# A change to a kernel

A Trainium2 kernel in raw Bass. Each change is traced through the code before it is run; then its result is given, and at the end why.

## The inputs

From the reference program:

~~~python
kernel_name = 'mk_gnn_resnorm_d2_gnn_r8_17d0fb'
~~~

The reference program's inputs, by name, type and shape:

~~~text
x: float32 [12500, 128]
src: int32 [400000]
dst: int32 [400000]
edge_attr_64: float32 [400000, 64]
edge_weight: float32 [400000]
L0_gnn_W_self1: float32 [128, 150]
L0_gnn_W_neigh1: float32 [128, 150]
L0_gnn_b1: float32 [150]
L0_gnn_W_self2: float32 [150, 128]
L0_gnn_W_neigh2: float32 [150, 128]
L0_gnn_b2: float32 [128]
L1_gnn_We1: float32 [64, 128]
L1_gnn_be1: float32 [128]
L1_gnn_We2: float32 [128, 128]
L1_gnn_be2: float32 [128]
L1_gnn_Wt: float32 [1, 128]
L1_gnn_bt: float32 [128]
L1_gnn_Wn1: float32 [256, 128]
L1_gnn_bn1: float32 [128]
L1_gnn_Wn2: float32 [128, 128]
L1_gnn_bn2: float32 [128]
~~~

## The kernel

This version passes the check below. Parts that the changes do not touch are left out, as marked.

~~~python
from contextlib import ExitStack
import concourse.bass as bass
from concourse import mybir
FP32 = mybir.dt.float32
BF16 = mybir.dt.bfloat16
I32 = mybir.dt.int32
ALU = mybir.AluOpType
ACT = mybir.ActivationFunctionType
AX = mybir.AxisListType
ds = bass.ds
P = 128
TILES = 5
GROUP = TILES * P
UNROLL = 5
WIN = 64
# ... lines 16 to 23 stand in the diff
class Names:
    pass
def wait_for(eng, sem, count):
    if isinstance(count, int) and count < 1:
        return
    eng.wait_ge(sem, count)
def copy_rows(eng, out, in_, sem):
    for a, b in ((0, 112), (112, SUB)):
        eng.dma_start(out[a:b], in_[a:b]).then_inc(sem, 16)
def edge_sweep(eng, step, total, unroll, lag, peel=2):
    for i in range(peel):
        for q in range(unroll):
            step(i, q)
    with eng.Fori(peel, total // unroll) as i:
        for q in range(unroll):
            step(i, q)
# ... lines 40 to 46 stand in the diff
        return None
    return n, i, q - lag
def node_sweep(eng, step, total, lag=0):
# ... lines 50 to 57 left out
def block_before(n, slot, turn, lag, total):
    m = n - lag
    if isinstance(m, int):
        return (m, m % 2, m // 2) if 0 <= m < total else None
    if lag % 2 == 0:
        return m, slot, turn - lag // 2
# ... lines 64 to 75 stand in the diff
    span_all = sb("span_all", [P, m.NG], FP32)
    widest = sb("widest", [P, 1], FP32)
    is_slow, is_fast = sb("is_slow", [P, 1], FP32), sb("is_fast", [P, 1], FP32)
    passes_f, again_f, most = (sb(n, [1, 1], FP32) for n in ("passes_f", "again_f", "most"))
    falls = sb("falls", [1, m.NG - 1], FP32)
# ... lines 81 to 150 stand in the diff
            nc.gpsimd.memset(t.identity[:], 0.0).then_inc(pool_chain, 1)
            pool.wait_ge(pool_chain, 1)
            nc.gpsimd.affine_select(out=t.identity[:], in_=t.identity[:], compare_op=ALU.not_equal, fill=1.0,
# ... lines 154 to 160 stand in the diff
            nc.gpsimd.memset(t.sums[:], 0.0).then_inc(ones_ready, 1)
        @block.vector
        def _(dve):
            done = [0]
            def then(ins):
                done[0] += 1
                ins.then_inc(chain, 1)
                dve.wait_ge(chain, done[0])
            dve.wait_ge(iota_ready, 2)
            then(nc.vector.tensor_copy(every_f[:], every_i[:]))
# ... lines 171 to 179 stand in the diff
            by_group = dst_f.rearrange("q (k e) -> q k e", e=GROUP)
# ... lines 181 to 198 stand in the diff
            then(nc.vector.tensor_scalar(is_fast[:], widest[:], float(WIN), None, ALU.is_lt))
            then(nc.vector.tensor_scalar(t.window_step[:], is_slow[:], float(WIN), None, ALU.mult))
            then(nc.vector.memset(start_f[:, m.PIECES - 1:m.PIECES], float(m.N - PIECE)))
# ... lines 202 to 219 left out
        @block.tensor
        def _(pe):
            pe.wait_ge(ones_ready, 2)
# ... lines 223 to 237 stand in the diff
    def then(ins):
        done[0] += 1
        ins.then_inc(chain, 1)
        dve.wait_ge(chain, done[0])
# ... lines 242 to 246 left out
    nc.vector.tensor_copy(t.base_int[:], t.base_next[0:1, :]).then_inc(base_ready, 1)
    dve.wait_ge(base_ready, 1)
def one_hot(nc, t, hot, g, slot):
    return nc.vector.tensor_tensor(
        hot[:, slot],
        t.iota_ps[:, 0:WIN].unsqueeze(1).to_broadcast([P, TILES, WIN]),
        t.rel[:, ds(g, 1), :].rearrange("p o j -> p (o j)").unsqueeze(2).to_broadcast([P, TILES, WIN]), ALU.is_equal)
def gather_groups(nc, pool, m, table, idx, rows, idx_loaded, sums_ready, gathers_started, rows_arrived):
    def step(i, q):
        g = i * UNROLL + q
        wait_for(pool, sums_ready, g - UNROLL + 1)
        pool.wait_ge(idx_loaded, g + 1)
        pool.sem_inc(gathers_started, 1)
# ... lines 260 to 270 stand in the diff
    for s in sems:
        nc.gpsimd.sem_clear(s)
    nc.all_engine_barrier()
# ... lines 274 to 278 left out
def pieces_alone(nc, m, t, side):
# ... lines 280 to 285 left out
    with nc.Block() as block:
        @block.sync
        def _(sp):
# ... lines 289 to 293 left out
            sp.wait_ge(side.stored, side.count * m.PIECES)
        @block.tensor
        def _(pe):
            every_piece(pe, side.tensor)
        @block.scalar
        def _(act):
            every_piece(act, side.scalar)
        @block.vector
        def _(dve):
            every_piece(dve, lambda dve, k, q: side.vector(dve, k, q, t.every_start))
        @block.gpsimd
        def _(pool):
            pool.wait_ge(side.stored, side.count * m.PIECES)
    clear_counts(nc, side.sems)
# ... lines 308 to 325 left out
    z, own = sb("piece_z", [P, PARTS, P], FP32), sb("piece_own", [P, PARTS, P], FP32)
    p_x, p_h, p_out = (pb(n, [P, 512], FP32) for n in ("piece_p_x", "piece_p_h", "piece_p_out"))
    p_hA, p_hB = p_h[:, 0:PIECE], p_h[0:HB, PIECE:2 * PIECE]
    x_in, flipped, copied, chain = sem("x_in"), sem("x_flipped"), sem("x_copied"), sem("inv_chain")
# ... lines 330 to 337 left out
        first = piece_start(sp, m, starts, k)
# ... lines 339 to 386 left out
    side = Names()
    side.load, side.store, side.tensor, side.scalar, side.vector = load, store, tensor, scalar, vector
    side.stored, side.count = stored, 32
    side.sems = [x_in, flipped, copied, chain, mean_ready, h_summed, h_ready, out_summed, out_ready, storing, stored]
    return side
def second_nodes(nc, m, d, t, sb, pb, sem):
    own, u, normed = (sb(n, [P, PARTS, P], FP32) for n in ("piece_own", "piece_u", "piece_normed"))
    inv, mean = sb("piece_inv", [P, PIECE], FP32), sb("piece_mean", [P, PIECE], FP32)
    stats, moments = sb("piece_stats", [P, PARTS, 6], FP32), sb("piece_moments", [P, PARTS, 2], FP32)
    std, scale = sb("piece_std", [P, PARTS], FP32), sb("piece_scale", [P, PARTS], FP32)
    x1T = sb("piece_x1T", [P, PIECE], FP32)
    rest, y = sb("piece_rest", [P, PARTS, P], FP32), sb("piece_y", [P, PARTS, P], FP32)
    degrees = sb("piece_degrees", [1, PIECE], FP32)
    p_mean, p_x1, p_y, p_bias = (pb(n, [P, 512], FP32) for n in ("piece_p_mean", "piece_p_x1", "piece_p_y", "piece_p_bias"))
    own_in, chain, mean_ready, mean_flipped = sem("own_in"), sem("inv_chain"), sem("mean_ready"), sem("mean_flipped")
# ... lines 402 to 413 left out
        first = piece_start(sp, m, starts, k)
# ... lines 415 to 455 left out
    def vector(dve, k, q, starts):
        if q == 2:
            wait_for(dve, bias_summed, k)
            nc.vector.tensor_copy(degrees[:], t.degree[0:1, ds(piece_start(dve, m, starts, k), PIECE)])
            take_mean(nc, dve, m, t, k, starts, inv, mean, chain, mean_flipped).then_inc(mean_ready, 1)
            dve.wait_ge(mean_ready, k + 1)
        if q == 5:
# ... lines 463 to 465 left out
            nc.vector.tensor_tensor(u[:].rearrange("p j f -> p (j f)"), p_mean[:, 0:PIECE],
                                    own[:].rearrange("p j f -> p (j f)"), ALU.add).then_inc(u_ready, 1)
            dve.wait_ge(u_ready, k + 1)
            for j in range(PARTS):
                last = nc.vector.bn_stats(stats[:, j, :], u[:, j, :])
            last.then_inc(stats_ready, 1)
            dve.wait_ge(stats_ready, k + 1)
            dve.sem_inc(aggregate_started, 1)
            for j in range(PARTS):
                last = nc.vector.bn_aggr(moments[:, j, :], stats[:, j, :])
            last.then_inc(moments_ready, 1)
        if q == 6:
            dve.wait_ge(std_ready, k + 1)
            nc.vector.reciprocal(scale[:], std[:]).then_inc(scale_ready, 1)
# ... lines 480 to 482 left out
            for j in range(PARTS):
                last = nc.vector.tensor_scalar(normed[:, j, :], u[:, j, :], moments[:, j, 0:1], scale[:, j:j + 1],
                                               ALU.subtract, ALU.mult)
            last.then_inc(normed_ready, 1)
        if q == 7:
# ... lines 488 to 490 left out
            nc.vector.scalar_tensor_tensor(rest[:].rearrange("p j f -> p (j f)"), normed[:].rearrange("p j f -> p (j f)"),
                                           2.0, p_bias[:, 0:PIECE], ALU.mult, ALU.add).then_inc(rest_ready, 1)
    side = Names()
    side.load, side.store, side.tensor, side.scalar, side.vector = load, store, tensor, scalar, vector
    side.stored, side.count = stored, 32
    side.sems = [own_in, chain, mean_ready, mean_flipped, u_ready, stats_ready, aggregate_started, moments_ready, std_ready,
                 scale_ready, normed_ready, bias_summed, rest_ready, x1_flipped, x1_copied, y_summed, y_ready, storing, stored]
    return side
def sum_neighbours(nc, m, d, t, table, count_degrees, nodes_step, sb, pb, sem):
    side = nodes_step(nc, m, d, t, sb, pb, sem)
# ... lines 501 to 513 stand in the diff
            def _(pool):
                gather_groups(nc, pool, m, table, idx, rows, idx_loaded, sums_ready, gathers_started, rows_arrived)
            @block.scalar
            def _(act):
# ... lines 518 to 527 stand in the diff
            def _(dve):
                set_windows(nc, dve, m, t, chain, base_ready)
                def step(i, q):
                    now = item(i, q, 0, UNROLL, m.NG)
                    if now:
# ... lines 533 to 538 stand in the diff
                        base = dve.value_load(t.base_int[0:1, ds(g, 1)], min_val=0, max_val=m.N)
                        wait_for(dve, window_added, g)
                        dve.wait_ge(sums_ready, g + 1)
# ... lines 542 to 544 left out
                        nc.vector.tensor_tensor(t.sums[:, w], t.sums[:, w], win[bank[slot]][:, 0:WIN],
                                                ALU.add).then_inc(window_added, 1)
                    if q == 2:
                        dve.wait_ge(window_added, min(i * UNROLL + 1, m.NG) if isinstance(i, int) else i * UNROLL + 1)
# ... lines 549 to 551 left out
            def _(pe):
                def step(i, q):
                    now = item(i, q, 0, UNROLL, m.NG)
                    if now:
# ... lines 556 to 570 stand in the diff
            @block.sync
            def _(sp):
                side.load(sp, 0, t.piece_start)
# ... lines 574 to 579 left out
                sp.wait_ge(side.stored, side.count * m.PIECES)
        clear_counts(nc, sems, gathered=True)
# ... lines 582 to 595 left out
def clear_sums(nc, m, t, tiles, sb, pb, sem):
    width = m.N + WIN
    cuts = [0, width // 3, 2 * width // 3, width]
    with nc.Block() as block:
        @block.vector
        def _(dve):
# ... lines 602 to 605 left out
        def _(pool):
# ... lines 607 to 616 left out
def third_nodes(nc, m, d, t, sb, pb, sem):
    rest, u, normed = (sb(n, [SUB, 2, NJ, P], FP32) for n in ("rest", "u", "normed"))
    stats, moments = sb("stats", [SUB, 2, NJ, 6], FP32), sb("moments", [SUB, 2, NJ, 2], FP32)
    std, scale, shift = (sb(n, [SUB, 2, NJ], FP32) for n in ("std", "scale", "shift"))
# ... lines 621 to 628 left out
    HALF = NJ // 2
    def flat(ap):
        return ap.rearrange("p j f -> p (j f)")
    with nc.Block() as block:
# ... lines 633 to 669 left out
        def _(pe):
            def step(n, slot, turn):
                pe.wait_ge(total_ready, n + 1)
                wait_for(pe, u_ready, n - 1)
                for j in range(NJ):
                    last = nc.tensor.matmul(p_out[slot][0:SUB, j * P:(j + 1) * P], by_sub(total[:, slot])[:, j, :],
                                            t.Wm2[:], start=True, stop=True)
                last.then_inc(out_summed, 1)
            node_sweep(pe, step, m.NB)
        @block.vector
        def _(dve):
            def step(n, slot, turn):
                now = block_before(n, slot, turn, 0, m.NB)
# ... lines 683 to 691 left out
                if late:
                    b, s, use = late
                    dve.wait_ge(std_ready, b + 1)
                    nc.vector.reciprocal(scale[:, s, :], std[:, s, :]).then_inc(scale_ready, 1)
                    dve.wait_ge(scale_ready, b + 1)
                    wait_for(dve, stored[s], use * 32)
                    nc.vector.scalar_tensor_tensor(shift[:, s, :], moments[:, s, :, 0], -1.0, scale[:, s, :],
                                                   ALU.mult, ALU.mult).then_inc(shift_ready, 1)
                    for j in range(HALF):
                        last = nc.vector.tensor_scalar(normed[:, s, j, :], u[:, s, j, :], moments[:, s, j, 0:1],
                                                       scale[:, s, j:j + 1], ALU.subtract, ALU.mult)
                    last.then_inc(first_normed, 1)
                if now:
                    b, s, use = now
                    dve.wait_ge(u_ready, b + 1)
                    for j in range(NJ):
                        last = nc.vector.bn_stats(stats[:, s, j, :], u[:, s, j, :])
                    last.then_inc(stats_ready, 1)
                    dve.wait_ge(stats_ready, b + 1)
                    dve.sem_inc(aggregates_started, 1)
                    for j in range(NJ):
                        last = nc.vector.bn_aggr(moments[:, s, j, :], stats[:, s, j, :])
# ... lines 714 to 760 stand in the diff
            def _(pool):
                gather_groups(nc, pool, m, d["y"], idx, rows, idx_loaded, sums_ready, gathers_started, rows_arrived)
            @block.sync
# ... lines 764 to 894 stand in the diff
    m.PIECES = m.NG // UNROLL
# ... lines 896 to 903 stand in the diff
            with ExitStack() as part:
                sems = []
                def sem(name):
                    sems.append(part.enter_context(nc.semaphore(tag + name)))
                    return sems[-1]
                build(*args, lambda n, s, dt: part.enter_context(nc.sbuf_tensor(tag + n, s, dt)),
                      lambda n, s, dt: part.enter_context(nc.psum_tensor(tag + n, s, dt)), sem)
                clear_counts(nc, sems)
        def sb(name, shape, dt):
            return whole.enter_context(nc.sbuf_tensor(name, shape, dt))
        t = Names()
        t.rel = sb("rel", [P, m.NG, TILES], FP32)
        t.src_idx = sb("src_idx", [P, m.NG, TILES], I32)
        t.fast_base, t.base_now, t.base_next = (sb(n, [P, m.NG], FP32) for n in ("fast_base", "base_now", "base_next"))
        t.base_int = sb("base_int", [1, m.NG], I32)
        t.piece_start, t.every_start = sb("piece_start", [1, m.PIECES], I32), sb("every_start", [1, m.PIECES], I32)
# ... lines 920 to 935 stand in the diff
        run("load_", load_and_index, nc, m, d, t)
        with nc.sbuf_tensor("degree", [P, m.N + WIN], FP32) as t.degree:
# ... lines 938 to 940 left out
            run("sum_z_", sum_neighbours, nc, m, d, t, d["z"], False, second_nodes)
            run("clear_y_", clear_sums, nc, m, t, [t.sums])
# ... lines 943 to 949 stand in the diff
    "L1_gnn_Wt": "Wt", "L1_gnn_bt": "bt", "L1_gnn_Wn1": "Wm1", "L1_gnn_bn1": "bm1",
    "L1_gnn_Wn2": "Wm2", "L1_gnn_bn2": "bm2",
}
def kernel(**inputs):
    import numpy as np
    import concourse.bacc as bacc
# ... lines 956 to 963 stand in the diff
    d["out"] = nc.dram_tensor("out", list(inputs["x"].shape), FP32, kind="ExternalOutput").ap()
    gnn(nc, d)
    got = run_bass_kernel_spmd(nc, [arrays], core_ids=[0])
    return got.results[0]["out"]
~~~

## The check

Each version is built for the chip and then run in the instruction-level simulator with its race detector on. The run must end, and the outputs must be finite and agree with the reference within bounds. A version can fail by a data race, a semaphore race, a deadlock, NaN or inf, wrong values, a read of memory that it has not written, or a refusal by the build. The simulator fills memory that was never written with NaN and refuses most reads of bytes that still belong to an earlier tile. The race detector takes semaphore waits and drains, with what follows from them, as order. Queue order serves between TensorE's matmuls and transposes, except in the row-tile case below; on another engine it does not order a compute instruction's write after an earlier compute instruction's read, whatever the distance. It also counts as data races, when nothing orders them, two engines on one PSUM bank and 32-partition quadrant, reads included; two matmuls from different row tiles of one tiling mode into one bank and quadrant; and two Pool instructions in which different Q7 cores both read or both write the same 16 partitions, the cores being counted from each operand's start partition. A wait on an engine's compute instruction covers its earlier compute instructions. Most reads of SBUF or PSUM bytes last written under another tensor's name are refused, padding included.

## Change 1, to the kernel above

~~~diff
--- before.py
+++ after.py
@@ -16,8 +16,8 @@
 BLOCK = 500
 SUB = 125
 NJ = BLOCK // SUB
-CHUNKS = 2 * UNROLL
-CHUNK_TILES = ((0, 3), (3, 5))
+HALF = GROUP // 2
+AHEAD = 3
 PARTS = 2
 PIECE = PARTS * P
 EPS = 1e-5
@@ -40,7 +40,7 @@
     for q in range(lag):
         step(total // unroll + q // unroll, q % unroll)
 def item(i, q, lag, unroll, total):
-    if q < lag:
+    while q < lag:
         i, q = i - 1, q + unroll
     n = i * unroll + q - lag
     if isinstance(n, int) and not 0 <= n < total:
@@ -64,12 +64,9 @@
     return m, 1 - slot, turn - (lag + 1) // 2 + slot
 def load_and_index(nc, m, d, t, sb, pb, sem):
     rows = m.E // SUB
-    dst_i, src_i = sb("dst_i", [SUB, rows], I32), sb("src_i", [SUB, rows], I32)
-    dst_f, src_f = dst_i[:].bitcast(FP32), src_i[:].bitcast(FP32)
-    rest = sb("rest", [SUB, rows], FP32)
-    parts = sb("parts", [SUB, 3, rows], BF16)
-    wt_row = sb("wt_row", [1, P], FP32)
-    wt_parts = sb("wt_parts", [1, 3, P], BF16)
+    dst_i = sb("dst_i", [SUB, rows], I32)
+    dst_f = dst_i[:].bitcast(FP32)
+    rel_i = t.rel[:].bitcast(I32)
     groups_row = rows // GROUP
     low = sb("low", [SUB, groups_row], FP32)
     span = sb("span", [SUB, groups_row], FP32)
@@ -81,70 +78,41 @@
     start_f, steps, every_f = (sb(n, [1, m.PIECES], FP32) for n in ("start_f", "steps", "every_f"))
     every_i = sb("every_i", [1, m.PIECES], I32)
     iota_i, iota_f = sb("iota_i", [1, WIN], I32), sb("iota_f", [1, WIN], FP32)
-    FLIPS = 4
-    flip = [pb(f"flip{n}", [P, 512], FP32) for n in range(FLIPS)]
-    dst_in, src_in, weight_in, params_in = sem("dst_in"), sem("src_in"), sem("weight_in"), sem("params_in")
+    dst_in, rel_in, src_in, params_in = sem("dst_in"), sem("rel_in"), sem("src_in"), sem("params_in")
     identity_ready, iota_ready, ones_ready = sem("identity_ready"), sem("iota_ready"), sem("ones_ready")
-    dst_float, src_float, iota_float = sem("dst_float"), sem("src_float"), sem("iota_float")
-    low_ready, part_cut, part_taken, wt_ready = sem("low_ready"), sem("part_cut"), sem("part_taken"), sem("wt_ready")
-    low_stored, parts_stored, wt_stored = sem("low_stored"), sem("parts_stored"), sem("wt_stored")
-    low_back, wt_back = sem("low_back"), sem("wt_back")
-    flipped, even_copied, odd_copied = sem("flipped"), sem("even_copied"), sem("odd_copied")
+    dst_float, rel_float, iota_float = sem("dst_float"), sem("rel_float"), sem("iota_float")
+    low_ready, low_stored, low_back = sem("low_ready"), sem("low_stored"), sem("low_back")
     chain, pool_chain, iota_spread = sem("chain"), sem("pool_chain"), sem("iota_spread")
-    flips = [(src, out, k, j) for src, out in ((src_f, t.src_idx), (dst_f, t.rel))
-             for k in range(groups_row) for j in range(TILES)]
-    def take_flip(copy, n):
-        _, out, k, j = flips[n]
-        return copy(out[:].rearrange("p (q k) j -> p q k j", k=groups_row)[:, :, k, j], flip[n % FLIPS][:, 0:SUB])
     with nc.Block() as block:
         @block.sync
         def _(sp):
-            copy_rows(sp, src_i, d["src"].rearrange("(q r) -> q r", q=SUB), src_in)
             copy_rows(sp, dst_i, d["dst"].rearrange("(q r) -> q r", q=SUB), dst_in)
-            copy_rows(sp, rest, d["edge_weight"].rearrange("(q r) -> q r", q=SUB), weight_in)
-            sp.dma_start(wt_row[:], d["Wt"]).then_inc(weight_in, 16)
+            sp.dma_start(rel_i, d["dst_tiles"].rearrange("p (g j) -> p g j", j=TILES)).then_inc(rel_in, 16)
+            sp.dma_start(t.src_idx[:], d["src_tiles"].rearrange("p (g j) -> p g j", j=TILES)).then_inc(src_in, 16)
             sp.wait_ge(low_ready, 1)
             sp.dma_start(d["low"].rearrange("(q k) -> q k", q=SUB), low[:]).then_inc(low_stored, 16)
             sp.dma_start(d["span"].rearrange("(q k) -> q k", q=SUB), span[:]).then_inc(low_stored, 16)
             sp.wait_ge(low_stored, 32)
             sp.dma_start(t.fast_base[:], d["low"].partition_broadcast(P)).then_inc(low_back, 16)
             sp.dma_start(span_all[:], d["span"].partition_broadcast(P)).then_inc(low_back, 16)
-            sp.wait_ge(wt_ready, 1)
-            sp.dma_start(d["wt_parts"].rearrange("(o c) f -> o c f", o=1), wt_parts[:]).then_inc(wt_stored, 16)
-            sp.wait_ge(wt_stored, 16)
-            for c in range(3):
-                sp.dma_start(t.Wt9[3 * c:3 * c + 3, :], d["wt_parts"]).then_inc(wt_back, 16)
-            for c in range(3):
-                sp.wait_ge(part_cut, c + 1)
-                copy_rows(sp, d["weight_parts"][c, :].rearrange("(q r) -> q r", q=SUB), parts[:, c, :], parts_stored)
-            sp.wait_ge(wt_back, 48)
             sp.wait_ge(low_back, 32)
-            sp.wait_ge(parts_stored, 96)
+            sp.wait_ge(src_in, 16)
         @block.scalar
         def _(act):
-            act.wait_ge(src_in, 32)
-            nc.scalar.copy(src_f, src_i[:]).then_inc(src_float, 1)
             loads = [
-                (t.We1[:], d["We1"]), (t.We2[:], d["We2"]), (t.Wm_x[:], d["Wm1"][0:P, :]), (t.Wm_e[:], d["Wm1"][P:2 * P, :]),
+                (t.We1[0:m.A, :], d["We1"]), (t.We1[m.A:2 * m.A, :], d["We1"]),
+                (t.We2[:], d["We2"]), (t.Wm_x[:], d["Wm1"][0:P, :]), (t.Wm_e[:], d["Wm1"][P:2 * P, :]),
                 (t.Wm2[:], d["Wm2"]), (t.Ws1[:], d["Ws1"]), (t.Wn1[:], d["Wn1"]),
                 (t.Wn2a[:], d["Wn2"][0:P, :]), (t.Wn2b[:], d["Wn2"][P:m.H, :]),
                 (t.Ws2a[:], d["Ws2"][0:P, :]), (t.Ws2b[:], d["Ws2"][P:m.H, :]),
                 (t.b1a[:], d["b1"][0:P].rearrange("(f o) -> f o", o=1)), (t.b1b[:], d["b1"][P:m.H].rearrange("(f o) -> f o", o=1)),
                 (t.be1[:], d["be1"].rearrange("(f o) -> f o", o=1)), (t.be2[:], d["be2"].rearrange("(f o) -> f o", o=1)),
-                (t.bt[:], d["bt"].rearrange("(f o) -> f o", o=1)),
+                (t.bt[:], d["bt"].rearrange("(f o) -> f o", o=1)), (t.Wt[:], d["Wt"].rearrange("o f -> f o")),
                 (t.b2[:], d["b2"].partition_broadcast(P)), (t.bm1[:], d["bm1"].partition_broadcast(P)),
                 (t.bm2[:], d["bm2"].partition_broadcast(P)),
             ]
             for out, in_ in loads:
                 act.dma_start(out, in_).then_inc(params_in, 16)
-            for n in range(0, len(flips), 2):
-                act.wait_ge(flipped, n + 1)
-                take_flip(nc.scalar.copy, n).then_inc(even_copied, 1)
-            act.wait_ge(weight_in, 48)
-            for c in range(3):
-                if c > 0:
-                    act.wait_ge(part_taken, c)
-                nc.scalar.copy(parts[:, c, :], rest[:]).then_inc(part_cut, 1)
             act.wait_ge(params_in, 16 * len(loads))
         @block.gpsimd
         def _(pool):
@@ -154,7 +122,7 @@
                                     base=0, pattern=[[-1, P]], channel_multiplier=1).then_inc(identity_ready, 1)
             nc.gpsimd.iota(iota_i[:], pattern=[[1, WIN]], base=0, channel_multiplier=0).then_inc(iota_ready, 1)
             nc.gpsimd.iota(every_i[:], pattern=[[PIECE, m.PIECES]], base=0, channel_multiplier=0).then_inc(iota_ready, 1)
-            nc.gpsimd.memset(t.ones[:], 1.0).then_inc(ones_ready, 1)
+            nc.gpsimd.memset(t.ones16[:], 1.0).then_inc(ones_ready, 1)
             nc.gpsimd.memset(t.ones_row[:], 1.0).then_inc(ones_ready, 1)
             nc.gpsimd.memset(t.eps[:], EPS).then_inc(ones_ready, 1)
             nc.gpsimd.memset(t.zeros[:], 0.0).then_inc(ones_ready, 1)
@@ -171,9 +139,6 @@
             then(nc.vector.tensor_scalar(every_f[:], every_f[:], float(m.N - PIECE), None, ALU.min))
             then(nc.vector.tensor_copy(t.every_start[:], every_f[:]))
             nc.vector.tensor_copy(iota_f[:], iota_i[:]).then_inc(iota_float, 1)
-            for n in range(1, len(flips) // 2, 2):
-                dve.wait_ge(flipped, n + 1)
-                take_flip(nc.vector.tensor_copy, n).then_inc(odd_copied, 1)
             dve.wait_ge(dst_in, 32)
             nc.vector.tensor_copy(dst_f, dst_i[:]).then_inc(dst_float, 1)
             dve.wait_ge(dst_float, 1)
@@ -181,18 +146,9 @@
             then(nc.vector.tensor_reduce(low[:], by_group, axis=AX.X, op=ALU.min))
             then(nc.vector.tensor_reduce(span[:], by_group, axis=AX.X, op=ALU.max))
             nc.vector.tensor_tensor(span[:], span[:], low[:], ALU.subtract).then_inc(low_ready, 1)
-            for n in range(len(flips) // 2 + (len(flips) // 2 + 1) % 2, len(flips), 2):
-                dve.wait_ge(flipped, n + 1)
-                take_flip(nc.vector.tensor_copy, n).then_inc(odd_copied, 1)
-            dve.wait_ge(weight_in, 48)
-            then(nc.vector.tensor_copy(wt_parts[:, 0, :], wt_row[:]))
-            then(nc.vector.tensor_tensor(wt_row[:], wt_row[:], wt_parts[:, 0, :], ALU.subtract))
-            then(nc.vector.tensor_copy(wt_parts[:, 1, :], wt_row[:]))
-            then(nc.vector.tensor_tensor(wt_row[:], wt_row[:], wt_parts[:, 1, :], ALU.subtract))
-            nc.vector.tensor_copy(wt_parts[:, 2, :], wt_row[:]).then_inc(wt_ready, 1)
-            for c in range(2):
-                dve.wait_ge(part_cut, c + 1)
-                nc.vector.tensor_tensor(rest[:], rest[:], parts[:, c, :], ALU.subtract).then_inc(part_taken, 1)
+            dve.wait_ge(rel_in, 16)
+            nc.vector.tensor_copy(t.rel[:], rel_i).then_inc(rel_float, 1)
+            dve.wait_ge(rel_float, 1)
             dve.wait_ge(low_back, 32)
             then(nc.vector.tensor_reduce(widest[:], span_all[:], axis=AX.X, op=ALU.max))
             then(nc.vector.tensor_scalar(is_slow[:], widest[:], float(WIN), None, ALU.is_ge))
@@ -223,15 +179,6 @@
             pe.wait_ge(iota_float, 1)
             nc.tensor.matmul(t.iota_ps[:, 0:WIN], t.ones_row[:], iota_f[:], start=True, stop=True).then_inc(iota_spread, 1)
             pe.wait_ge(identity_ready, 1)
-            pe.wait_ge(src_float, 1)
-            for n, (source, _, k, j) in enumerate(flips):
-                if n == len(flips) // 2:
-                    pe.wait_ge(dst_float, 1)
-                if n >= FLIPS:
-                    pe.wait_ge(odd_copied if n % 2 else even_copied, (n - FLIPS) // 2 + 1)
-                nc.tensor.transpose(flip[n % FLIPS][:, 0:SUB],
-                                    source.rearrange("q (k p j) -> q k j p", p=P, j=TILES)[:, k, j, :],
-                                    t.identity[0:SUB, 0:SUB]).then_inc(flipped, 1)
             pe.wait_ge(iota_spread, 1)
 def set_windows(nc, dve, m, t, chain, base_ready):
     done = [0]
@@ -260,11 +207,13 @@
         for j in range(TILES):
             nc.gpsimd.indirect_dma_start(
                 out=rows[:, q, j, :], out_offset=None, in_=table,
-                in_offset=bass.IndirectOffsetOnAxis(ap=idx[:, q, j:j + 1], axis=0)).then_inc(rows_arrived[q][j], 16)
+                in_offset=bass.IndirectOffsetOnAxis(ap=idx[:, q, j:j + 1], axis=0)).then_inc(rows_arrived[q], 16)
     edge_sweep(pool, step, m.NG, UNROLL, 0)
-    for slot in rows_arrived:
-        for tile_arrived in slot:
-            pool.wait_ge(tile_arrived, m.NG // UNROLL * 16)
+    for slot_arrived in rows_arrived:
+        pool.wait_ge(slot_arrived, m.NG // UNROLL * 16 * TILES)
+def load_index(nc, act, t, idx, rows_arrived, idx_loaded, g, body, slot):
+    wait_for(act, rows_arrived[slot], body * 16 * TILES)
+    nc.scalar.copy(idx[:, slot, :], t.src_idx[:, ds(g, 1), :].rearrange("p o j -> p (o j)")).then_inc(idx_loaded, 1)
 def clear_counts(nc, sems, gathered=False):
     if gathered:
         nc.gpsimd.dma_reset()
@@ -501,13 +450,14 @@
     idx = sb("idx", [P, UNROLL, TILES], I32)
     rows = sb("rows", [P, UNROLL, TILES, P], FP32)
     hot = sb("hot", [P, UNROLL, TILES, WIN], FP32)
+    hot_sum = sb("hot_sum", [P, UNROLL, WIN], BF16)
     bank = (0, 1, 0, 1, 2)
     win = [pb(f"win{b}", [P, 512], FP32) for b in range(3)]
     idx_loaded, gathers_started = sem("idx_loaded"), sem("gathers_started")
-    rows_arrived = [[sem(f"rows_arrived{q}_{j}") for j in range(TILES)] for q in range(UNROLL)]
-    hot_ready, sums_ready, window_added = sem("hot_ready"), sem("sums_ready"), sem("window_added")
+    rows_arrived = [sem(f"rows_arrived{q}") for q in range(UNROLL)]
+    hot_ready, hot_summed, sums_ready, window_added = sem("hot_ready"), sem("hot_summed"), sem("sums_ready"), sem("window_added")
     chain, base_ready = sem("chain"), sem("base_ready")
-    sems = [idx_loaded, gathers_started, *[a for slot in rows_arrived for a in slot], hot_ready, sums_ready, window_added, chain, base_ready, *side.sems]
+    sems = [idx_loaded, gathers_started, *rows_arrived, hot_ready, hot_summed, sums_ready, window_added, chain, base_ready, *side.sems]
     def one_pass():
         with nc.Block() as block:
             @block.gpsimd
@@ -518,10 +468,7 @@
                 def step(i, q):
                     now = item(i, q, 0, UNROLL, m.NG)
                     if now:
-                        g, _, slot = now
-                        wait_for(act, sums_ready, g - UNROLL + 1)
-                        nc.scalar.copy(idx[:, slot, :], t.src_idx[:, ds(g, 1), :].rearrange("p o j -> p (o j)")
-                                       ).then_inc(idx_loaded, 1)
+                        load_index(nc, act, t, idx, rows_arrived, idx_loaded, *now)
                     piece_steps(side.scalar, act, m, i - 1, q)
                 edge_sweep(act, step, m.NG, UNROLL, 3 * UNROLL, 4)
             @block.vector
@@ -533,6 +480,11 @@
                         g, _, slot = now
                         wait_for(dve, sums_ready, g - UNROLL + 1)
                         one_hot(nc, t, hot, g, slot).then_inc(hot_ready, 1)
+                        if count_degrees:
+                            dve.wait_ge(hot_ready, g + 1)
+                            with nc.allow_low_precision(reason="counts up to TILES are exact in bfloat16"):
+                                nc.vector.tensor_reduce(hot_sum[:, slot, :], hot[:, slot].rearrange("p j w -> p w j"),
+                                                        axis=AX.X, op=ALU.add).then_inc(hot_summed, 1)
                     late = item(i, q, 2, UNROLL, m.NG)
                     if late:
                         g, _, slot = late
@@ -556,15 +508,15 @@
                         g = now[0]
                         wait_for(pe, window_added, g - 1)
                         pe.wait_ge(hot_ready, g + 1)
-                        for j in range(TILES):
-                            pe.wait_ge(rows_arrived[q][j], i * 16 + 16)
+                        if count_degrees:
+                            pe.wait_ge(hot_summed, g + 1)
+                        pe.wait_ge(rows_arrived[q], i * 16 * TILES + 16 * TILES)
                         for j in range(TILES):
                             last = nc.tensor.matmul(win[bank[q]][:, 0:WIN], rows[:, q, j, :], hot[:, q, j, :],
                                                     start=j == 0, stop=j == TILES - 1)
                         if count_degrees:
-                            for j in range(TILES):
-                                last = nc.tensor.matmul(win[bank[q]][:, WIN:2 * WIN], t.ones[:], hot[:, q, j, :],
-                                                        start=j == 0, stop=j == TILES - 1)
+                            last = nc.tensor.matmul(win[bank[q]][:, WIN:2 * WIN], t.ones16[:], hot_sum[:, q, :],
+                                                    start=True, stop=True)
                         last.then_inc(sums_ready, 1)
                     piece_steps(side.tensor, pe, m, i, q)
                 edge_sweep(pe, step, m.NG, UNROLL, 2 * UNROLL, 3)
@@ -714,47 +666,31 @@
                     last.then_inc(moments_ready, 1)
             node_sweep(dve, step, m.NB, 1)
 def sum_messages(nc, m, d, t, sb, pb, sem):
-    A = d["attr"].shape[1]
     idx = sb("idx", [P, UNROLL, TILES], I32)
     rows = sb("rows", [P, UNROLL, TILES, P], FP32)
     hot = sb("hot", [P, UNROLL, TILES, WIN], FP32)
-    attr = sb("attr", [P, UNROLL, TILES, A], FP32)
-    when = sb("when", [9, UNROLL, GROUP], BF16)
-    wide = 3 * P
-    attrT = sb("attrT", [A, 2, wide], FP32)
-    hid = sb("hid", [P, 2, wide], FP32)
-    gate = sb("gate", [P, 2, wide], FP32)
-    gated = sb("gated", [P, 2, wide], FP32)
-    p_attr, p_hid, p_edge = pb("p_attr", [P, 512], FP32), pb("p_hid", [P, 512], FP32), pb("p_edge", [P, 512], FP32)
-    p_time, p_msg = pb("p_time", [P, 512], FP32), pb("p_msg", [P, 512], FP32)
-    win = [pb("win0", [P, 512], FP32), pb("win1", [P, 512], FP32)]
+    attr = sb("attr", [2 * m.A, UNROLL, HALF], FP32)
+    when = sb("when", [P, UNROLL, GROUP], FP32)
+    hid = sb("hid", [P, 2, 2, HALF], FP32)
+    gate = sb("gate", [P, 2, 2, HALF], FP32)
+    gated = sb("gated", [P, 2, GROUP], FP32)
+    p_hid, p_edge, p_msg = (pb(n, [P, 2, 512], FP32) for n in ("p_hid", "p_edge", "p_msg"))
+    msg = p_msg[:].rearrange("p b c -> p (b c)")
+    win = pb("win", [P, 512], FP32)
     idx_loaded, gathers_started = sem("idx_loaded"), sem("gathers_started")
-    rows_arrived = [[sem(f"rows_arrived{q}_{j}") for j in range(TILES)] for q in range(UNROLL)]
+    rows_arrived = [sem(f"rows_arrived{q}") for q in range(UNROLL)]
     attr_arrived = [sem(f"attr_arrived{q}") for q in range(UNROLL)]
     when_arrived = [sem(f"when_arrived{q}") for q in range(UNROLL)]
     hot_ready, sums_ready, window_added = sem("hot_ready"), sem("sums_ready"), sem("window_added")
     chain, base_ready = sem("chain"), sem("base_ready")
-    attr_flipped, attr_copied = sem("attr_flipped"), sem("attr_copied")
-    hid_summed, hid_ready = sem("hid_summed"), sem("hid_ready")
-    edge_summed, time_summed, gate_ready, gated_ready = sem("edge_summed"), sem("time_summed"), sem("gate_ready"), sem("gated_ready")
+    hid_summed, hid_ready, edge_summed = sem("hid_summed"), sem("hid_ready"), sem("edge_summed")
+    gate_ready, gated_ready = sem("gate_ready"), sem("gated_ready")
     msg_summed, msg_added, msg_ready = sem("msg_summed"), sem("msg_added"), sem("msg_ready")
-    sems = [idx_loaded, gathers_started, *[a for slot in rows_arrived for a in slot], *attr_arrived, *when_arrived, hot_ready, sums_ready,
-            window_added, chain, base_ready, attr_flipped, attr_copied, hid_summed, hid_ready, edge_summed,
-            time_summed, gate_ready, gated_ready, msg_summed, msg_added, msg_ready]
-    NC = 2 * m.NG
-    attr_d = d["attr"].rearrange("(g p j) a -> g p (j a)", p=P, j=TILES)
-    def chunk(i, q, lag):
-        found = item(i, q, lag, CHUNKS, NC)
-        if found is None:
-            return None
-        c, body, at = found
-        k = Names()
-        k.c, k.buf, k.first = c, at % 2, at % 2 == 0
-        k.group, k.body, k.slot = body * UNROLL + at // 2, body, at // 2
-        k.t0, k.t1 = CHUNK_TILES[at % 2]
-        k.nt = k.t1 - k.t0
-        k.w = k.nt * P
-        return k
+    sems = [idx_loaded, gathers_started, *rows_arrived, *attr_arrived, *when_arrived, hot_ready, sums_ready,
+            window_added, chain, base_ready, hid_summed, hid_ready, edge_summed,
+            gate_ready, gated_ready, msg_summed, msg_added, msg_ready]
+    def group(i, q, lag):
+        return item(i, q, lag, UNROLL, m.NG)
     def one_pass():
         with nc.Block() as block:
             @block.gpsimd
@@ -764,131 +700,115 @@
             def _(sp):
                 def step(i, q):
                     g = i * UNROLL + q
-                    wait_for(sp, attr_flipped, g * 2 - 2 * UNROLL + 2)
-                    sp.dma_start(attr[:, q].rearrange("p j a -> p (j a)"),
-                                 attr_d[ds(g, 1), :, :].rearrange("o p c -> (o p) c")).then_inc(attr_arrived[q], 16)
-                    wait_for(sp, time_summed, g * 2 - 2 * UNROLL + 2)
-                    for c in range(3):
-                        sp.dma_start(when[3 * c:3 * c + 3, q, :],
-                                     d["weight_parts"][c:c + 1, ds(g * GROUP, GROUP)].to_broadcast([3, GROUP])
-                                     ).then_inc(when_arrived[q], 16)
+                    wait_for(sp, hid_summed, g - UNROLL + 1)
+                    sp.dma_start(attr[:, q, :], d["attr"][ds(g, 1), :, :].rearrange("o p c -> (o p) c")
+                                 ).then_inc(attr_arrived[q], 16)
+                    wait_for(sp, gate_ready, g - UNROLL + 1)
+                    sp.dma_start(when[:, q, :], d["edge_weight"][ds(g * GROUP, GROUP)].partition_broadcast(P)
+                                 ).then_inc(when_arrived[q], 16)
                 edge_sweep(sp, step, m.NG, UNROLL, 0)
             @block.tensor
             def _(pe):
                 def step(i, q):
-                    k = chunk(i, q, 0)
-                    if k:
-                        pe.wait_ge(attr_arrived[k.slot], k.body * 16 + 16)
-                        wait_for(pe, attr_copied, k.c)
-                    k = chunk(i, q, 1)
-                    if k:
-                        pe.wait_ge(attr_copied, k.c + 1)
-                        wait_for(pe, hid_ready, k.c)
-                        nc.tensor.matmul(p_hid[:, 0:k.w], t.We1[:], attrT[:, k.buf, 0:k.w], start=True, stop=True
-                                         ).then_inc(hid_summed, 1)
-                    k = chunk(i, q, 0)
-                    if k:
-                        for j in range(k.t0, k.t1):
-                            last = nc.tensor.transpose(p_attr[0:A, (j - k.t0) * P:(j - k.t0 + 1) * P], attr[:, k.slot, j, :],
-                                                       t.identity[:])
-                        last.then_inc(attr_flipped, 1)
-                    k = chunk(i, q, 2)
-                    if k:
-                        pe.wait_ge(when_arrived[k.slot], k.body * 48 + 48)
-                        wait_for(pe, gate_ready, k.c)
-                        nc.tensor.matmul(p_time[:, 0:k.w].rearrange("f (j p) -> f j p", p=P), t.Wt9[:],
-                                         when[:, k.slot, :].rearrange("r (p j) -> r j p", j=TILES)[:, k.t0:k.t1, :],
-                                         start=True, stop=True).then_inc(time_summed, 1)
-                        pe.wait_ge(hid_ready, k.c + 1)
-                        wait_for(pe, gated_ready, k.c)
-                        nc.tensor.matmul(p_edge[:, 0:k.w], t.We2[:], hid[:, k.buf, 0:k.w], start=True, stop=True
-                                         ).then_inc(edge_summed, 1)
-                    k = chunk(i, q, 3)
-                    if k:
-                        pe.wait_ge(gated_ready, k.c + 1)
-                        wait_for(pe, msg_added, k.c)
-                        for j in range(k.nt):
-                            last = nc.tensor.matmul(p_msg[:, j * P:(j + 1) * P], gated[:, k.buf, j * P:(j + 1) * P], t.Wm_e[:],
+                    now = group(i, q, 0)
+                    if now:
+                        n, body, slot = now
+                        pe.wait_ge(attr_arrived[slot], body * 16 + 16)
+                        wait_for(pe, hid_ready, n)
+                        for h in range(2):
+                            own = slice(h * m.A, (h + 1) * m.A)
+                            last = nc.tensor.matmul(p_hid[:, h, 0:HALF], t.We1[own, :], attr[own, slot, :], start=True, stop=True)
+                        last.then_inc(hid_summed, 1)
+                    now = group(i, q, 2)
+                    if now:
+                        n, body, slot = now
+                        pe.wait_ge(gated_ready, n + 1)
+                        wait_for(pe, msg_added, n)
+                        for j in range(TILES):
+                            last = nc.tensor.matmul(msg[:, j * P:(j + 1) * P], gated[:, slot % 2, j * P:(j + 1) * P], t.Wm_e[:],
                                                     start=True, stop=True)
                         last.then_inc(msg_summed, 1)
-                    k = chunk(i, q, 6)
-                    if k and k.first:
-                        pe.wait_ge(msg_ready, k.c + 2)
-                        pe.wait_ge(hot_ready, k.group + 1)
-                        wait_for(pe, window_added, k.group if k.slot == 0 else k.group - 1)
+                    now = group(i, q, 1)
+                    if now:
+                        n, body, slot = now
+                        pe.wait_ge(hid_ready, n + 1)
+                        wait_for(pe, gated_ready, n)
+                        for h in range(2):
+                            last = nc.tensor.matmul(p_edge[:, h, 0:HALF], t.We2[:], hid[:, slot % 2, h, :], start=True, stop=True)
+                        last.then_inc(edge_summed, 1)
+                    now = group(i, q, 3)
+                    if now:
+                        n, body, slot = now
+                        pe.wait_ge(msg_ready, n + 1)
+                        pe.wait_ge(hot_ready, n + 1)
+                        wait_for(pe, window_added, n)
                         for j in range(TILES):
-                            last = nc.tensor.matmul(win[k.slot % 2][:, 0:WIN], rows[:, k.slot, j, :], hot[:, k.slot, j, :],
+                            last = nc.tensor.matmul(win[:, 0:WIN], rows[:, slot, j, :], hot[:, slot, j, :],
                                                     start=j == 0, stop=j == TILES - 1)
                         last.then_inc(sums_ready, 1)
-                edge_sweep(pe, step, NC, CHUNKS, 7)
+                edge_sweep(pe, step, m.NG, UNROLL, 3)
             @block.scalar
             def _(act):
                 def step(i, q):
-                    k = chunk(i, q, 0)
-                    if k and k.first:
-                        wait_for(act, msg_added, k.c - 2 * UNROLL + 2)
-                        nc.scalar.copy(idx[:, k.slot, :], t.src_idx[:, ds(k.group, 1), :].rearrange("p o j -> p (o j)")
-                                       ).then_inc(idx_loaded, 1)
-                    if k:
-                        act.wait_ge(attr_flipped, k.c + 1)
-                        wait_for(act, hid_summed, k.c - 1)
-                        nc.scalar.copy(attrT[:, k.buf, 0:k.w], p_attr[0:A, 0:k.w]).then_inc(attr_copied, 1)
-                    k = chunk(i, q, 1)
-                    if k:
-                        act.wait_ge(hid_summed, k.c + 1)
-                        wait_for(act, edge_summed, k.c - 1)
-                        nc.scalar.activation(hid[:, k.buf, 0:k.w], p_hid[:, 0:k.w], ACT.Relu, bias=t.be1[:, 0:1]
+                    now = group(i, q, 0)
+                    if now:
+                        load_index(nc, act, t, idx, rows_arrived, idx_loaded, *now)
+                    now = group(i, q, AHEAD)
+                    if now:
+                        n, body, slot = now
+                        act.wait_ge(hid_summed, n + 1)
+                        wait_for(act, edge_summed, n - 1)
+                        nc.scalar.activation(hid[:, slot % 2], p_hid[:, :, 0:HALF], ACT.Relu, bias=t.be1[:, 0:1]
                                              ).then_inc(hid_ready, 1)
-                    k = chunk(i, q, 2)
-                    if k:
-                        act.wait_ge(time_summed, k.c + 1)
-                        wait_for(act, gated_ready, k.c - 1)
-                        nc.scalar.activation(gate[:, k.buf, 0:k.w], p_time[:, 0:k.w], ACT.Sigmoid, bias=t.bt[:, 0:1]
-                                             ).then_inc(gate_ready, 1)
-                    k = chunk(i, q, 4)
-                    if k:
-                        act.wait_ge(msg_added, k.c + 1)
-                        nc.scalar.activation(rows[:, k.slot, k.t0:k.t1, :], rows[:, k.slot, k.t0:k.t1, :], ACT.Relu
-                                             ).then_inc(msg_ready, 1)
-                edge_sweep(act, step, NC, CHUNKS, 4)
+                        act.wait_ge(when_arrived[slot], body * 16 + 16)
+                        wait_for(act, gated_ready, n - 1)
+                        nc.scalar.activation(gate[:, slot % 2].rearrange("p h c -> p (h c)"), when[:, slot, :], ACT.Sigmoid,
+                                             bias=t.bt[:, 0:1], scale=t.Wt[:, 0:1]).then_inc(gate_ready, 1)
+                    now = group(i, q, AHEAD + 2)
+                    if now:
+                        n, body, slot = now
+                        act.wait_ge(msg_added, n + 1)
+                        nc.scalar.activation(rows[:, slot], rows[:, slot], ACT.Relu).then_inc(msg_ready, 1)
+                edge_sweep(act, step, m.NG, UNROLL, AHEAD + 2)
             @block.vector
             def _(dve):
                 set_windows(nc, dve, m, t, chain, base_ready)
                 def step(i, q):
-                    k = chunk(i, q, 2)
-                    if k:
-                        dve.wait_ge(gate_ready, k.c + 1)
-                        dve.wait_ge(edge_summed, k.c + 1)
-                        wait_for(dve, msg_summed, k.c - 1)
-                        nc.vector.scalar_tensor_tensor(gated[:, k.buf, 0:k.w], p_edge[:, 0:k.w], t.be2[:, 0:1],
-                                                       gate[:, k.buf, 0:k.w], ALU.add, ALU.mult).then_inc(gated_ready, 1)
-                    k = chunk(i, q, 3)
-                    if k:
-                        for j in range(k.t0, k.t1):
-                            dve.wait_ge(rows_arrived[k.slot][j], k.body * 16 + 16)
-                        dve.wait_ge(msg_summed, k.c + 1)
-                        at = rows[:, k.slot, k.t0:k.t1, :].rearrange("p j f -> p (j f)")
-                        nc.vector.tensor_tensor(at, p_msg[:, 0:k.w], at, ALU.add).then_inc(msg_added, 1)
-                    k = chunk(i, q, 4)
-                    if k and k.first:
-                        wait_for(dve, sums_ready, k.group - UNROLL + 1)
-                        one_hot(nc, t, hot, k.group, k.slot).then_inc(hot_ready, 1)
-                    k = chunk(i, q, 7)
-                    if k and k.first:
-                        base = dve.value_load(t.base_int[0:1, ds(k.group, 1)], min_val=0, max_val=m.N)
-                        wait_for(dve, window_added, k.group)
-                        dve.wait_ge(sums_ready, k.group + 1)
+                    now = group(i, q, 2)
+                    if now:
+                        n, body, slot = now
+                        dve.wait_ge(rows_arrived[slot], body * 16 * TILES + 16 * TILES)
+                        dve.wait_ge(msg_summed, n + 1)
+                        at = rows[:, slot].rearrange("p j f -> p (j f)")
+                        nc.vector.tensor_tensor(at, msg[:, 0:GROUP], at, ALU.add).then_inc(msg_added, 1)
+                    now = group(i, q, 1)
+                    if now:
+                        n, body, slot = now
+                        dve.wait_ge(gate_ready, n + 1)
+                        dve.wait_ge(edge_summed, n + 1)
+                        wait_for(dve, msg_summed, n - 1)
+                        nc.vector.scalar_tensor_tensor(gated[:, slot % 2, :].rearrange("p (h c) -> p h c", h=2),
+                                                       p_edge[:, :, 0:HALF], t.be2[:, 0:1],
+                                                       gate[:, slot % 2], ALU.add, ALU.mult).then_inc(gated_ready, 1)
+                        wait_for(dve, sums_ready, n - UNROLL + 1)
+                        one_hot(nc, t, hot, n, slot).then_inc(hot_ready, 1)
+                    now = group(i, q, 4)
+                    if now:
+                        n, body, slot = now
+                        base = dve.value_load(t.base_int[0:1, ds(n, 1)], min_val=0, max_val=m.N)
+                        wait_for(dve, window_added, n)
+                        dve.wait_ge(sums_ready, n + 1)
                         w = ds(base, WIN)
-                        nc.vector.tensor_tensor(t.sums[:, w], t.sums[:, w], win[k.slot % 2][:, 0:WIN],
-                                                ALU.add).then_inc(window_added, 1)
-                edge_sweep(dve, step, NC, CHUNKS, 8)
+                        nc.vector.tensor_tensor(t.sums[:, w], t.sums[:, w], win[:, 0:WIN], ALU.add).then_inc(window_added, 1)
+                edge_sweep(dve, step, m.NG, UNROLL, 4)
         clear_counts(nc, sems, gathered=True)
     all_passes(nc, m, t, one_pass)
 def gnn(nc, d):
     m = Names()
     m.N, F = d["x"].shape
-    m.E = d["src"].shape[0]
+    m.E = d["dst"].shape[0]
     m.H = d["Ws1"].shape[1]
+    m.A = d["We1"].shape[0]
     m.NG = m.E // GROUP
     m.NB = m.N // BLOCK
     assert F == P and m.NG * GROUP == m.E and m.NG % UNROLL == 0 and m.NB * BLOCK == m.N and m.E % (SUB * GROUP) == 0
@@ -896,8 +816,6 @@
     assert m.PIECES * PIECE >= m.N
     m.WINDOWS = -(-m.N // WIN)
     d["low"], d["span"] = (nc.dram_tensor(n, [m.NG], FP32).ap() for n in ("group_low", "group_span"))
-    d["weight_parts"] = nc.dram_tensor("weight_parts", [3, m.E], BF16).ap()
-    d["wt_parts"] = nc.dram_tensor("wt_parts_d", [3, P], BF16).ap()
     d["z"], d["own"], d["rest"], d["y"] = (nc.dram_tensor(n, [m.N, P], FP32).ap() for n in ("z_d", "own_d", "rest_d", "y_d"))
     with ExitStack() as whole:
         def run(tag, build, *args):
@@ -920,16 +838,15 @@
         t.passes, t.again = sb("passes", [1, 1], I32), sb("again", [1, 1], I32)
         t.slow_base, t.window_step = sb("slow_base", [P, 1], FP32), sb("window_step", [P, 1], FP32)
         t.identity = sb("identity", [P, P], FP32)
-        t.ones, t.ones_row, t.eps = sb("ones", [P, P], FP32), sb("ones_row", [1, P], FP32), sb("eps", [P, 1], FP32)
-        t.We1 = sb("We1", list(d["We1"].shape), FP32)
+        t.ones16, t.ones_row, t.eps = sb("ones16", [P, P], BF16), sb("ones_row", [1, P], FP32), sb("eps", [P, 1], FP32)
+        t.We1 = sb("We1", [2 * m.A, P], FP32)
         t.We2, t.Wm_x, t.Wm_e, t.Wm2 = (sb(n, [P, P], FP32) for n in ("We2", "Wm_x", "Wm_e", "Wm2"))
         t.Ws1, t.Wn1 = sb("Ws1", [P, m.H], FP32), sb("Wn1", [P, m.H], FP32)
         t.Wn2a, t.Ws2a = sb("Wn2a", [P, P], FP32), sb("Ws2a", [P, P], FP32)
         t.Wn2b, t.Ws2b = sb("Wn2b", [m.H - P, P], FP32), sb("Ws2b", [m.H - P, P], FP32)
         t.b1a, t.b1b = sb("b1a", [P, 1], FP32), sb("b1b", [m.H - P, 1], FP32)
-        t.be1, t.be2, t.bt = (sb(n, [P, 1], FP32) for n in ("be1", "be2", "bt"))
+        t.be1, t.be2, t.bt, t.Wt = (sb(n, [P, 1], FP32) for n in ("be1", "be2", "bt", "Wt"))
         t.b2, t.bm1, t.bm2 = (sb(n, [P, P], FP32) for n in ("b2", "bm1", "bm2"))
-        t.Wt9 = sb("Wt9", [9, P], BF16)
         t.iota_ps = whole.enter_context(nc.psum_tensor("iota_ps", [P, 512], FP32))
         t.zeros = sb("zeros", [P, 1], FP32)
         t.sums = sb("sums", [P, m.N + WIN], FP32)
@@ -943,7 +860,7 @@
         run("messages_", sum_messages, nc, m, d, t)
         run("third_", third_nodes, nc, m, d, t)
 INPUTS = {
-    "x": "x", "src": "src", "dst": "dst", "edge_attr_64": "attr", "edge_weight": "edge_weight",
+    "x": "x", "src": "src_tiles", "dst": "dst", "edge_attr_64": "attr", "edge_weight": "edge_weight",
     "L0_gnn_W_self1": "Ws1", "L0_gnn_W_neigh1": "Wn1", "L0_gnn_b1": "b1",
     "L0_gnn_W_self2": "Ws2", "L0_gnn_W_neigh2": "Wn2", "L0_gnn_b2": "b2",
     "L1_gnn_We1": "We1", "L1_gnn_be1": "be1", "L1_gnn_We2": "We2", "L1_gnn_be2": "be2",
@@ -956,8 +873,14 @@
     from concourse.bass_utils import run_bass_kernel_spmd
     nc = bacc.Bacc("TRN2", target_bir_lowering=False, num_devices=1)
     arrays, d = {}, {}
-    for name, short in INPUTS.items():
-        a = np.ascontiguousarray(inputs[name])
+    laid = {name: np.asarray(inputs[name]) for name in INPUTS}
+    edges, channels = laid["edge_attr_64"].shape
+    laid["src"] = laid["src"].reshape(edges // P, P).T
+    laid["dst_tiles"] = laid["dst"].reshape(edges // P, P).T
+    laid["edge_attr_64"] = laid["edge_attr_64"].reshape(edges // GROUP, 2, HALF, channels).transpose(0, 1, 3, 2).reshape(
+        edges // GROUP, 2 * channels, HALF)
+    for name, short in (*INPUTS.items(), ("dst_tiles", "dst_tiles")):
+        a = np.ascontiguousarray(laid[name])
         arrays[f"in_{name}"] = a
         ap = nc.dram_tensor(f"in_{name}", a.shape, mybir.dt.from_np(a.dtype), kind="ExternalInput").ap()
         d[short] = ap
~~~

### Trace

1. The diff, hunk by hunk.
- Constants: CHUNKS and CHUNK_TILES go; HALF = 320 and AHEAD = 3 arrive.
- `item`: `if q < lag` becomes `while q < lag`.
- `load_and_index`: src and dst arrive pre-tiled by DMA into `t.src_idx` and, through a bitcast, `t.rel`. The flips, weight parts and their semaphores go; `We1` is loaded twice, `Wt` as a column, and `t.ones16` is bf16.
- `gather_groups`, `load_index`: one `rows_arrived[q]` per slot, 80 counts per body.
- `sum_neighbours`: a bf16 `hot_sum` per slot and one degree matmul.
- `sum_messages`: whole groups; `attr`, `when`, `hid`, `gate`, `gated` are new shapes; `p_hid`, `p_edge`, `p_msg` have two banks each, `win` one.
- `gnn`, `kernel`: m.A, tensors and host layouts.

2. Load phase. Who writes `t.rel` before DVE converts it? SP loads `rel_i` with `rel_in` += 16, DVE waits `rel_in` 16, then `tensor_copy(t.rel[:], rel_i)` works in place over identical 4-byte elements, followed by a wait on `rel_float`. Host `dst.reshape(E/128, 128).T` gives [p, tile], split as `(g j)`, so rel[p,g,j] is edge (5g+j)·128+p. `src_tiles` uses the same rule. SP waits `src_in` before the block ends. Each removed flip wait went with its flip. The two `We1` copies fill partitions 0 to A-1 and A to 2A-1 of `[2 * m.A, P]`. This closes.

3. `rows_arrived`: can five gathers on one semaphore meet a wait early? Consumers wait `i * 16 * TILES + 16 * TILES`, so body 0 needs 80, all five gathers. The gather of g+5 waits `sums_ready` g+1, and the PE has waited for the full 80 before that. No later increment can fill an earlier count. `load_index` for g=5 waits `rows_arrived[0]` ≥ 80, after the gathers reading idx slot 0 have landed.

4. `hot_sum`. DVE waits `hot_ready` g+1 before reducing; PE waits `hot_summed` g+1. Slot reuse is held by `wait_for(dve, sums_ready, g - UNROLL + 1)`. Counts up to 5 are exact in bf16 and the build guard is opened by `allow_low_precision`. Both operands of the degree matmul are bf16. Its `start=True` clears bits in the bank after the five-tile accumulation has finished; per the Trainium skill's PSUM page only bits are cleared, not data, so the first sum stands.

5. PSUM in `sum_messages`: 2+2+2+1 banks plus `iota_ps` is 8, exactly all. `p_hid[:, h, 0:HALF]` is 320 floats in bank h. The `msg` slices j=0..3 fill bank 0, j=4 starts bank 1; none straddles. The two `We1` matmuls use different row strips, but h=0 always writes its own bank and h=1 the other, so no row tiles share a bank. `p_hid` reuse is held by `wait_for(pe, hid_ready, n)`, `p_edge` by `gated_ready` n, `p_msg` by `msg_added` n, `win` by `window_added` n.

6. Deadlock question. PE at step T issues hid(T), msg(T-2), edge(T-1), sums(T-3). ACT at step T+2 issues hid(T-1), gate(T-1), relu(T-3). DVE at step T issues add(T-2), gated(T-1), window(T-4).
sums(T-3) needs relu(T-3), which needs add(T-3) at DVE step T-1 and msg(T-3) at PE step T-1. It also needs window(T-4), which comes after gated(T-1); that needs edge(T-1), issued earlier on PE, and gate(T-1), before relu(T-3) on ACT. `load_index` at ACT step T+2 needs gather T-3, which needs sums of T-7. No cycle appears.

7. Double buffers. `hid[:, slot % 2]`, `gate[:, slot % 2]` and `gated[:, slot % 2]` are chosen by slot, and `item` returns slot 0..4.
Group n: 0 1 2 3 4 5 6 gives slot 0 1 2 3 4 0 1 and buffer 0 1 0 1 0 0 1.
The old chunks used `at % 2` with CHUNKS = 10, an even count, so parity carried over; here UNROLL = 5 is odd. Groups 4 and 5 both use buffer 0, as do 9 and 10, and so on. Do the waits, written for distance two, cover distance one?

8. `hid` at n=5. ACT runs `act.wait_ge(hid_summed, n + 1)` with 6 and `wait_for(act, edge_summed, n - 1)` with 4, then writes `hid[:, 0]`. edge_summed 4 means edge matmuls for groups 0 to 3 are done. Group 4's edge matmul reads `hid[:, 0]` and raises edge_summed to 5, which is not waited for.
Does hid_summed 6 imply it? In PE step 5 the order is hid(5), msg(3), edge(4). hid(5) is issued before edge(4), so its increment says nothing of edge(4).

9. Indirect orders for the same pair. ACT step 8 starts with load_index(8): `rows_arrived[3]` ≥ 80, the gather of group 3, whose sums_ready wait is below 1. ACT step 7 ended with relu(2), which waits `msg_added` ≥ 3; DVE makes add(2) at its step 4, before gated(3), so this reaches no edge beyond group 2. gate(4) waits `gated_ready` ≥ 3. None reaches edge(4). In the other direction, edge(4) waits `hid_ready` ≥ 5, reached by hid(4). So the ACT write of hid for group 5 and the PE read for group 4 are unordered. edge(4) stands behind msg(3), so it may well come later than ACT's write.

10. `gate` at n=5: ACT waits `gated_ready` ≥ 4, groups 0 to 3, while DVE's gated(4) still reads `gate[:, 0]`. gated(4) itself needs edge(4), shown unordered in step 9. A second unordered pair, on another engine.

11. `gated` at n=5: `wait_for(dve, msg_summed, n - 1)` asks only for 4. DVE step 6, however, first runs add(4), which waits `msg_summed` ≥ 5, so msg(4) has read `gated[:, 0]`. This one closes through program position of the wait.

12. Remaining slots: `attr` is held by `hid_summed` g-4, `when` by `gate_ready` g-4, `hot` by `sums_ready` n-4; the five-slot index returns at distance five, so parity plays no part. The host attr layout [2·A, 320] puts edge h·320+c in half h, matching `gated` flattened and `when`.

13. Forecast. The load and layer-0 changes close on the printed lines. In the message phase the odd UNROLL makes groups 4 and 5 share `hid` and `gate` buffers while `edge_summed` and `gated_ready` are waited for one count short. No schedule orders those pairs, so the race detector should report ACT's write of `hid` or `gate` for group 5 against the read for group 4. Wrong values could follow, but the race is met first.

Verdict before the run: it fails with a data race (chance of passing: 4 in 100).

### Result

The version failed with a data race.

~~~text
RaceCondition: Single-core race (core 0)
WRITE(messages_hid) without proper synchronization with prior op READ(messages_hid) which is PE instruction #10427, but this WRITE is only synchronized with PE instructions through #10421.
Prior Instruction I-5188 :  PE Matmult wait:S[messages_gated_ready]>=4 out=[dt.float32@messages_p_edge_set:[[1024, 128], [1, 320]]] in=[dt.float32@messages_hid_set:[[1280, 128], [1, 320]], dt.float32@We2_set:[[128, 128], [1, 128]]] start_tensor_calc=True stop_tensor_calc=True tile_size=(128, 128) tile_position=(0, 0) 
Current Instruction I-5529 : ACT Activation wait:S[messages_edge_summed]>=4 out=[dt.float32@messages_hid_set:[[1280, 128], [1, 640]]] in=[dt.float32@messages_p_hid_set:[[1024, 128], [512, 2], [1, 320]], dt.float32@be1_set:[[1, 128], [1, 1]], 1, 0] func=ActivationFunctionType.Relu  update:S[messages_hid_ready]++1
~~~

## Trying a fix

Step 8 found it: PE #10427 (`gated_ready` >= 4) is group 4's edge matmul; ACT's `edge_summed` >= 4 precedes group 5's `hid` write, covering PE only through #10421. Slot 0 needs counts of n there and in step 10's `gate` wait; step 11 covers `gated`.

~~~diff
--- before.py
+++ after.py
@@ -758,9 +758,9 @@
                         n, body, slot = now
                         act.wait_ge(hid_summed, n + 1)
-                        wait_for(act, edge_summed, n - 1)
+                        wait_for(act, edge_summed, n if slot == 0 else n - 1)
                         nc.scalar.activation(hid[:, slot % 2], p_hid[:, :, 0:HALF], ACT.Relu, bias=t.be1[:, 0:1]
                                              ).then_inc(hid_ready, 1)
                         act.wait_ge(when_arrived[slot], body * 16 + 16)
-                        wait_for(act, gated_ready, n - 1)
+                        wait_for(act, gated_ready, n if slot == 0 else n - 1)
                         nc.scalar.activation(gate[:, slot % 2].rearrange("p h c -> p (h c)"), when[:, slot, :], ACT.Sigmoid,
                                              bias=t.bt[:, 0:1], scale=t.Wt[:, 0:1]).then_inc(gate_ready, 1)
~~~

At slot 0 ACT now waits for group n-1's edge matmul before writing `hid`, and for its `gated` before writing `gate`; other slots keep distance two. Neither producer needs ACT's work for group n: edge(n-1) follows only hid(n), msg(n-2) and sums(n-4), whose relu(n-4) precedes on ACT. So no deadlock is expected, and no memory is added. The remaining risk is a second fault later in the messages phase, hidden by this race. Chance of passing: 88 in 100.

The patched version passed the check.

The run confirms that counts of n at slot 0 order both writes; the patched version was not run on a chip. It cures the fault: the overlap of group n's writes with group n-1's reads is given up at that wrap. The `gate` hunk was not tested alone. "follows only" is false: edge(n-1) also waits for `hid_ready` n and `gated_ready` n-1. Nor is it `edge_summed` 4 that covers PE through #10421: that count reaches edge(3) only. By the order of the matmuls #10421 fits the last matmul of hid(5), which `hid_summed` 6 covers, with the five of msg(3) between it and #10427. `wait_for(dve, msg_summed, n - 1)` needs no change, since add(n-1) has already waited on DVE for `msg_summed` n.

## Why change 1 failed

The deciding rule is in the code and message: a write must be ordered after the buffer's last read (waits and drains, with what follows from them, count as order), and a wait written for distance two suffices by itself only where the previous user is at least two back.

The original kernel had the same `- 1` wait, but CHUNKS = 10 kept the parity, so that distance held across every wrap.

The result on a chip could be wrong: the Trainium skill's architecture page calls unsynchronised access by independent engines a real hazard (not run).

The trace in hindsight. The forecast was right. Steps 7 and 8 decided it. Step 10's second pair on `gate` is not reported by the run; the patched version orders it too, by waiting for `gated_ready` n at slot 0.

Step 3 is false for `sum_messages`: "the PE has waited for the full 80"; there DVE waits on `rows_arrived` and PE follows through `msg_ready`, so its ordering still holds. Step 6 is off by one: "which needs sums of T-7"; the count is T-7, so the last group needed is T-8. The no-cycle finding stands. The patched version keeps the load layout, the single `rows_arrived` per slot, `hot_sum`, the eight banks and the two-buffer arrays, and passes with them.

To carry over. When a loop unit changes and a buffer is chosen by the slot's remainder, check that the unroll is a multiple of the buffer count; otherwise list the users across the wrap and see that each write is ordered after the true previous reader, by waits or drains, with what follows from them.
